# A change to a kernel

A Trainium2 kernel in raw Bass. Each change is traced through the code before it is run; then its result is given, and at the end why.

## The inputs

From the reference program:

~~~python
kernel_name = 'mk_pixart_resid_d4_seqx_r8_5deb8b'
~~~

The reference program's inputs, by name, type and shape:

~~~text
x: float32 [4, 512, 128]
ctx_1024: float32 [4, 77, 128]
condB_tau: float32 [4]
fside_BxS2_0: float32 [4, 77]
condB_pt: float32 [4]
_lenS2: int32 [4]
L0_xcond_Wq: float32 [128, 128]
L0_xcond_bq: float32 [128]
L0_xcond_Wk: float32 [128, 128]
L0_xcond_bk: float32 [128]
L0_xcond_Wv: float32 [128, 128]
L0_xcond_bv: float32 [128]
L0_xcond_Wo: float32 [128, 128]
L0_xcond_bo: float32 [128]
L0_ffn_router_w: float32 [128, 16]
L0_ffn_router_b: float32 [16]
L0_ffn_w1: float32 [16, 128, 256]
L0_ffn_b1: float32 [16, 256]
L0_ffn_w2: float32 [16, 256, 128]
L0_ffn_b2: float32 [16, 128]
L1_xcond_Wq: float32 [128, 128]
L1_xcond_bq: float32 [128]
L1_xcond_Wk: float32 [128, 128]
L1_xcond_bk: float32 [128]
L1_xcond_Wv: float32 [128, 128]
L1_xcond_bv: float32 [128]
L1_xcond_Wo: float32 [128, 128]
L1_xcond_bo: float32 [128]
L1_ffn_Wr: float32 [128, 8]
L1_ffn_br: float32 [8]
L1_ffn_W1: float32 [8, 128, 256]
L1_ffn_b1: float32 [8, 256]
L1_ffn_W2: float32 [8, 256, 128]
L1_ffn_b2: float32 [8, 128]
L2_xcond_W_a: float32 [128, 128]
L2_xcond_W_c: float32 [128, 256]
L2_ffn_in_proj_w: float32 [384, 128]
L2_ffn_in_proj_b: float32 [384]
L2_ffn_out_w: float32 [128, 128]
L2_ffn_out_b: float32 [128]
L2_ffn_ln1_g: float32 [128]
L2_ffn_ln1_b: float32 [128]
L2_ffn_router_w: float32 [8, 128]
L2_ffn_router_b: float32 [8]
L2_ffn_w1: float32 [8, 128, 128]
L2_ffn_b1: float32 [8, 128]
L2_ffn_w2: float32 [8, 128, 128]
L2_ffn_b2: float32 [8, 128]
L2_ffn_ln2_g: float32 [128]
L2_ffn_ln2_b: float32 [128]
L3_xcond_Wq: float32 [128, 128]
L3_xcond_bq: float32 [128]
L3_xcond_Wk: float32 [128, 128]
L3_xcond_bk: float32 [128]
L3_xcond_Wv: float32 [128, 128]
L3_xcond_bv: float32 [128]
L3_xcond_Wo: float32 [128, 128]
L3_xcond_bo: float32 [128]
L3_ffn_gate_w: float32 [16, 128]
L3_ffn_gate_bias: float32 [16]
L3_ffn_w1: float32 [16, 64, 128]
L3_ffn_w2: float32 [16, 128, 64]
L3_ffn_w3: float32 [16, 64, 128]
L3_ffn_ws1: float32 [64, 128]
L3_ffn_ws2: float32 [128, 64]
L3_ffn_ws3: float32 [64, 128]
~~~

## The kernel

This version passes the check below. Parts that the changes do not touch are left out, as marked.

~~~python
import functools
from contextlib import ExitStack
import numpy as np
import concourse.bass as bass
from concourse import mybir
from concourse.alu_op_type import AluOpType as ALU
F32 = mybir.dt.float32
BF16 = mybir.dt.bfloat16
U32 = mybir.dt.uint32
I32 = mybir.dt.int32
ACT = mybir.ActivationFunctionType
AX = mybir.AxisListType
P = 128
NB = 4
SQ = 512
TPB = SQ // P
NT = NB * TPB
SK = 77
CK = NB * SK
NH = 16
DK = P // NH
NG = 4
HPG = NH // NG
PAIRS = NH // 2
EPS = 1e-5
ATT_SCALE = float(np.float32(1.0) / np.sqrt(np.float32(DK)))
BIG = 1e30
POOL_FROM = 2
WINDOW, DEV_POW, MASKED = 16.0, 128.0, 1e9
PLACES = {
    0: {"M0": (0, 0, 0), "M1": (1, 0.7, 0), "M2": (2, 2, 0), "M3": (3, 3, 0), "MT": (5, 3, 7),
        "front": (1, 0, 3), "R": (2, 4, 5), "CT": (7, 6, 7), "Q": (2, 2, 3), "stats+": (0, 6, 0),
        "norm+": (0, 7, 0), "front+": (2, 0, 3), "stats": (1, 0, 0), "norm": (0, 1, 0)},
    2: {"M0": (0, 0, 0), "M1": (1, 1, 0), "M2": (2, 2, 0), "M3": (5, 5, 2), "MT": (7, 5, 7),
        "front": (1, 0, 2), "R": (2, 3, 3), "CT": (7, 6, 7), "Q": (2, 3, 3), "stats+": (2, 7, 2),
        "norm+": (0, 7, 0), "front+": (0, 0, 1), "stats": (0, 0, 0), "norm": (0, 1, 0)},
    5: {"front": (0, 0, 1), "R": (5, 5, 5), "CT": (7, 6, 7), "M0": (0, 0, 0), "M1": (1, 0, 0),
# ... lines 38 to 46 stand in the diff
    2: {("norm", 0): (0, 0.5, 0), ("front", 0): (1.2, 0, 1.5), ("R", 0): (2.5, 2.5, 3), ("rank", 0): (3.5, 0, 0),
        ("slots", 0): (0, 3.5, 0), ("stats", 1): (0, 7.1, 0)},
    3: {("norm", 1): (0, 0.1, 0), ("front", 1): (0.5, 0, 1), ("R", 1): (1.5, 1.5, 2), ("rank", 1): (2.5, 0, 0),
        ("slots", 1): (0, 2.5, 0), ("stats", 2): (0, 3.2, 0), ("norm", 2): (0, 3.4, 0), ("ends", 0): (6.5, 3.6, 0),
        ("front", 2): (5.5, 0, 5.5), ("rows", 0): (0, 5.5, 0), ("values", 0): (0, 5.6, 0), ("R", 2): (7.2, 7.2, 7), ("rank", 2): (7.6, 0, 0),
        ("slots", 2): (0, 7.6, 0)},
}
FIRST_PLACES = [((0, 0, 0), "Q", 0, 1), ((0, 0.5, 0), "stats", 0, 3), ((1, 0, 1), "front", 0, 2), ((3, 3, 0), "M0", 0, 1),
                ((4, 4, 0), "M1", 0, 1), ((2, 2.5, 2), "Q", 0, 2), ((5, 5, 0), "M2", 0, 1), ((6, 6, 0), "M3", 0, 1),
                ((7, 6.5, 7), "MT", 0, 1), ((0, 7, 0), "norm", 0, 3)]
LATE_PLACES = {
    (2, 0): [((0, 2.5, 0), "combine0", 1, 2), ((3, 3, 0), "M0", 2, 1), ((4, 4, 0), "M1", 2, 1), ((5, 5, 0), "M2", 2, 1),
             ((6, 6, 0), "M3", 2, 1), ((7, 6, 7), "MT", 2, 1), ((0, 7, 0), "combine1", 1, 2), ((0, 7.1, 0), "stats", 2, 2)],
    (2, 1): [((0, 0.5, 0), "norm", 2, 2), ((3, 0, 3), "front", 2, 2), ((4, 4.5, 4), "Q", 2, 2), ((0, 5.5, 0), "combine0", 1, 3),
             ((0, 5.6, 0), "combine1", 1, 3), ((0, 5.7, 0), "stats", 2, 3), ((7.1, 7.1, 0), "M0", 2, 2), ((0, 7.2, 0), "norm", 2, 3),
             ((7.3, 7.3, 0), "M1", 2, 2), ((7.4, 0, 7.4), "front", 2, 3), ((7.5, 7.5, 0), "M2", 2, 2), ((7.6, 7.9, 7.6), "Q", 2, 3),
             ((7.7, 7.7, 0), "M3", 2, 2), ((7.8, 7.8, 7.8), "MT", 2, 2)],
    (2, 2): [((3, 3.5, 0), "M0", 2, 3), ((4, 4.2, 0), "M1", 2, 3), ((5, 5, 0), "M2", 2, 3), ((6, 6, 0), "M3", 2, 3),
             ((7, 6.5, 7), "MT", 2, 3)],
}
BETWEEN = ((2, 1), (2, 3))
SORTED_PLACES = {
    2: {("stats", 0): (0, 0.1, 0), ("norm", 0): (0, 0.5, 0), ("front", 0): (2, 0, 2), ("stats", 1): (0, 3.1, 0),
        ("norm", 1): (0, 4.1, 0), ("front", 1): (5, 0, 5), ("R", 0): (7, 7.9, 7.9)},
    3: {("rank", 0): (0, 0, 0), ("slots", 0): (0, 0.2, 0), ("stats", 2): (0, 5.2, 0)},
}
EPILOGUE = {0: (3.5, 7, 7), (0, 3): (0.2, 3, 3), 2: (3.5, 5, 6), (2, 1): (0.9, 6, 6), (2, 2): (0.2, 2, 3), (2, 3): (0.5, 5, 5),
            6: (3.5, 7, 7), 7: (3.5, 8, 8)}
ATTN, ROUTED, SORTED, LOCAL, MHA, GLU = "attn", "routed", "sorted", "local", "mha", "glu"
LAYERS = [ATTN, ROUTED, ATTN, SORTED, LOCAL, MHA, ATTN, GLU]
NL = len(LAYERS)
ATTN_NO = {0: 0, 2: 1, 6: 2}
EXPERTS = {1: 16, 3: 8, 5: 8, 7: 16}
HIDDEN_CHUNKS = {1: 2, 3: 2, 5: 1}
GLU_PAIRS = 9
HALVES = 2
HT_TILES = NT // HALVES
SLOT_TILES = {3: HT_TILES + EXPERTS[3] - 1}
QUADS = {L: [range(t, min(t + TPB, n)) for t in range(0, n, TPB)] for L, n in SLOT_TILES.items()}
TOPK = 4
R_TILES = HT_TILES * TOPK + EXPERTS[1] - 1
R_REGION = HT_TILES * P + P
R_QUADS = [range(t, min(t + TPB, R_TILES)) for t in range(0, R_TILES, TPB)]
R_STEPS = HALVES * len(R_QUADS)
def r_quad(n):
    h, q = divmod(n, len(R_QUADS))
# ... lines 93 to 125 left out
class Slots:
    def __init__(self, made, read):
        self.made, self.read = made, read
# ... lines 129 to 138 left out
    def before(self, job):
        slot, n = self.where[job]
        return (self.read[slot], n - 1) if n > 1 else None
# ... lines 142 to 144 left out
    def is_read(self, job):
        slot, n = self.where[job]
        return self.read[slot], n
    def bank(self, job):
        return BANK[self.where[job][0]]
def build(nc, A, out):
    with ExitStack() as ctx:
# ... lines 152 to 155 left out
        PS = ctx.enter_context(nc.psum_tensor("psum_all", [P, 8, 512], F32))
# ... lines 157 to 172 left out
        w1[7], w3_7, w2[7] = (arena[:, 1152 * j:1152 * j + 1152].rearrange("p (e c) -> p e c", e=GLU_PAIRS)
# ... lines 174 to 184 left out
        stats = sb("stats", [P, TPB, 6])
# ... lines 186 to 230 left out
        r16 = sb("r16", [P, 4, TPB, 16])
# ... lines 232 to 238 left out
        GATED = GLU_PAIRS - 1
# ... lines 240 to 376 left out
        s_rsw = sem("routed_weight_args_ready")
        s_rse = sem("routed_weight_exps_ready")
        s_rsc = [sem(f"routed_rows_scattered{b}") for b in range(NB)]
        s_rxs = [sem(f"routed_rows_loaded{r}") for r in range(4)]
        s_rw1 = sem("first_weights_copied")
        s_rys = [sem(f"routed_values_stored{r}") for r in range(2)]
        s_rga = [sem(f"routed_values_gathered{x}") for x in range(NT // 2)]
        s_rcmb = sem("routed_values_combined")
        s_sc = [sem(f"rows_scattered{h}") for h in range(HALVES)]
        s_xs = [sem(f"sorted_rows_loaded{r}") for r in range(2)]
        s_ys = [sem(f"sorted_values_stored{r}") for r in range(2)]
        s_ga = [sem(f"values_gathered{b}") for b in range(NB)]
        units = [(L, b) for L in range(NL) for b in range(NB)]
        attn_units = [(L, b) for L, b in units if LAYERS[L] == ATTN]
        n_attn = {u: i for i, u in enumerate(attn_units)}
        moe_units = [(L, b) for L, b in units if LAYERS[L] in (MHA, GLU)]
        n_moe = {u: i for i, u in enumerate(moe_units)}
        def epilogue(u):
            return EPILOGUE.get(u, EPILOGUE.get(u[0]))
        def steps_of(L):
            return PAIRS if LAYERS[L] == ATTN else GLU_PAIRS if LAYERS[L] == GLU else EXPERTS[L]
        def following(u):
            L, b = u
            if b < NB - 1:
                return (L, b + 1)
            return (L + 1, 0) if L + 1 < NL and LAYERS[L + 1] not in (ROUTED, SORTED, LOCAL, MHA) else None
        def routed_ahead(u):
            L, b = u
            return (7, (b + 2) % NB) if (L, b) >= (6, 2) and (L, b) < (7, 2) else None
        def ahead(u, n):
            L, b = u
            v = (L, b + n) if b + n < NB else (L + 1, b + n - NB)
            return v if v[0] < NL and LAYERS[v[0]] == ATTN else None
        def plan(u, engine):
            L, b = u
            todo = []
            which = ("pe", "dve", "act").index(engine)
            if u == (0, 0):
                return sorted([(at[which], *x) for at, *x in FIRST_PLACES], key=lambda x: x[0])
            if u in LATE_PLACES:
                todo = [(at[which], *x) for at, *x in LATE_PLACES[u]]
                if L + 1 < NL and LAYERS[L + 1] == SORTED:
                    todo += [(at[which], stage, L + 1, n) for (stage, n), at in SORTED_PLACES.get(b, {}).items()]
                todo.sort(key=lambda x: x[0])
                return todo
            v = routed_ahead(u) if LAYERS[L] == GLU or following(u) == (7, 0) else following(u)
# ... lines 423 to 431 stand in the diff
            v = ahead(u, 3)
            if v:
                todo += [("stats", *v), ("norm", *v)]
            todo = [(PLACES[L][x[0] + "+" * (x[0] in ("stats", "norm", "front") and LAYERS[x[1]] == ATTN)][which], *x)
                    for x in todo]
            if L + 1 < NL and LAYERS[L + 1] in (ROUTED, SORTED):
                places = ROUTED_PLACES if LAYERS[L + 1] == ROUTED else SORTED_PLACES
                todo += [(at[which], stage, L + 1, n) for (stage, n), at in places.get(b, {}).items()]
            todo.sort(key=lambda x: x[0])
            return todo
        BEFORE = ([(stage, 0, 0) for stage in ("keys", "stats", "blocks", "norm", "values", "front", "Q", "split", "M0", "M1")]
                  + [("stats", 0, 1)] + [(stage, 0, 0) for stage in ("M2", "M3", "MT")]
                  + [(stage, 0, 1) for stage in ("norm", "front")] + [("stats", 0, 2), ("norm", 0, 2)])
        norms = [("in", L, b) for stage, L, b in BEFORE if stage == "stats"]
        for L, b in units:
            if LAYERS[L] == SORTED:
                if b == 0:
                    norms += [("in", L, NB - 1)]
                continue
            if LAYERS[L] == ROUTED:
                if b == 0:
                    norms += [("in", L, NB - 1), ("in", L + 1, 0), ("in", L + 1, 1)]
                continue
            if LAYERS[L] == LOCAL:
                if b == 0:
                    norms += [("in", L, 0), ("in", L, 1), ("in", L, 2), ("in", L + 1, 0), ("in", L, 3), ("in", L + 1, 1),
                              ("in", L + 1, 2), ("in", L + 1, 3)]
                continue
            if LAYERS[L] == MHA and b == 0:
                norms += [("ln1", L, c) for c in range(NB)]
            norms += [("in", *v) for _, stage, *v in plan((L, b), "dve")
                      if stage == "stats"]
            if LAYERS[L] == MHA:
                norms.append(("ln2", L, b))
        n_in = {x[1:]: i + 1 for i, x in enumerate(x for x in norms if x[0] == "in")}
        QD = [nc.dram_tensor(f"q_parts{u}", (P, 3, SQ), BF16, kind="Internal").ap() for u in range(1, len(attn_units))]
        def once(u):
            return u if u < 8 else u - 4
        def t1_placed(eng, u):
            eng.wait_ge(s_t1[once(u)], 16 * (12 if u < 1 else 3 if u < 8 else 6))
        def t2_placed(eng, u):
            eng.wait_ge(s_t2[once(u)], 16 * (12 if u < 1 else 3 if u < 8 else 6))
        def q_parts_free(eng, u):
            if u < 1:
                t1_placed(eng, u)
                t2_placed(eng, u)
# ... lines 478 to 486 left out
        def glu_summed(eng, n):
            b, p = divmod(n, GLU_PAIRS)
            if p < GLU_PAIRS - 1:
                eng.wait_ge(s_yglu, (GLU_PAIRS - 1) * b + p + 1)
# ... lines 491 to 494 left out
        def _(pe):
# ... lines 496 to 527 left out
            def project_q(L, b):
                have(("T", L, b))
                k = start(("Q", L, b), WIDE if (L, b) in BETWEEN else SMALL)
                finish(("Q", L, b), pe.matmul(PS[:, k, :], wattn[:, ATTN_NO[L], 0, :], XT[:, b, :],
# ... lines 532 to 552 left out
            def attn_unit(L, b, hook):
# ... lines 554 to 573 left out
                for p in range(PAIRS):
# ... lines 575 to 588 left out
                    hook(p, early=True)
# ... lines 590 to 593 left out
                    hook(p)
# ... lines 595 to 601 left out
            def route(L, b):
# ... lines 603 to 605 left out
                k = start(("R", L, b), SMALL)
# ... lines 607 to 609 left out
                finish(("R", L, b), mm)
            def turn_combine(L, b):
                n = n_moe[L, b]
                pe.wait_ge(s_cw, n + 1)
                k = start(("CT", L, b), SMALL)
# ... lines 615 to 617 left out
                finish(("CT", L, b), mm)
            def moe_unit(L, b, hook):
# ... lines 620 to 630 left out
                have(("CT", L, b))
# ... lines 632 to 636 left out
                for e in range(E):
# ... lines 638 to 648 left out
                    hook(e)
            def glu_unit(L, b, hook):
# ... lines 651 to 658 left out
                for p in range(GLU_PAIRS):
                    if p + 2 < GLU_PAIRS:
# ... lines 661 to 663 left out
                    pe.wait_ge(s_gated, GLU_PAIRS * b + p + 1)
                    for i in range(TPB):
                        mm = pe.matmul(PS[:, k, 128 * i:128 * i + 128], gl[:, (GLU_PAIRS * b + p) % 3, 1, 128 * i:128 * i + 128],
                                       w2[7][:, p, :], start=(p == 0 and i == 0), stop=(p == GLU_PAIRS - 1),
                                       skip_group_check=True)
                    if p == GLU_PAIRS - 1:
# ... lines 670 to 672 left out
                    hook(p)
# ... lines 674 to 783 left out
            def sorted_route(L, h):
# ... lines 785 to 787 left out
                k = start(("R", L, h), SMALL)
# ... lines 789 to 792 left out
                finish(("R", L, h), mm)
# ... lines 794 to 936 left out
            def stage_of(stage, L, b):
                if stage in ("stats", "norm", "blocks", "split", "slots", "rows", "combine0", "combine1") or (stage == "values" and LAYERS[L] == ROUTED):
# ... lines 939 to 950 left out
                elif stage == "R" and LAYERS[L] == SORTED:
# ... lines 952 to 954 left out
                elif stage == "Q" and (L, b) != (0, 1):
                    project_q(L, b)
                elif stage == "Q":
# ... lines 958 to 960 left out
                elif stage == "R":
                    route(L, b)
                elif stage == "CT":
# ... lines 964 to 968 left out
            for n, (L, b) in enumerate(units):
# ... lines 970 to 975 left out
                todo = plan((L, b), "pe")
                prev = units[n - 1] if n and LAYERS[units[n - 1][0]] == ATTN else None
                end = epilogue((L, b))
                def hook(step, early=False):
                    if prev and step == end[1] and L == 6 and not early:
                        attn_out(*prev)
                    for at, stage, *v in todo:
                        if int(at) != step:
                            continue
                        if (LAYERS[L] == ATTN and stage[0] == "M" and stage != "MT"
                                and not ((L, b) in LATE_PLACES and step == PAIRS - 1)):
                            max_scores(*v, int(stage[1]), range(NG // 2) if early else range(NG // 2, NG))
                        elif not early:
                            stage_of(stage, *v)
                    if early:
                        return
                    if prev and step == end[1] and L != 6:
                        attn_out(*prev)
                    if step == 1 and (L, b) == (5, 0):
                        keys(2)
                    if step == 1 and (L, b) == (5, 2):
                        values(2)
                {ATTN: attn_unit, MHA: moe_unit, GLU: glu_unit}[LAYERS[L]](L, b, hook)
        @block.vector
        def _(dve):
# ... lines 1001 to 1003 left out
            def link(ins):
                j = stage[0]
                count[j] += 1
                ins.then_inc(s_dve[j], 1)
                dve.wait_ge(s_dve[j], count[j])
# ... lines 1009 to 1011 left out
            def read(job, ins):
                ins.then_inc(slots.is_read(job)[0], 1)
            def settled(job):
                dve.wait_ge(*slots.is_read(job))
            def norm_stats(which, L, b, src):
# ... lines 1017 to 1019 left out
                for i in range(TPB):
                    ins = dve.bn_stats(stats[:, i, :], src[:, i, :])
                link(ins)
                for i in range(TPB):
                    ins = dve.bn_aggr(mv[:, n % 2, i, :], stats[:, i, :])
# ... lines 1025 to 1063 left out
            def keys(a):
                k = made(("K", a))
                read(("K", a), dve.tensor_scalar(kf[:, :], PS[:, k, 0:CK], col(f"bk{a}"), None, ALU.add))
# ... lines 1067 to 1085 left out
            def values(a):
# ... lines 1087 to 1096 left out
                read(("V", a), ins)
                settled(("V", a))
                dve.engine_nop().then_inc(s_v2, 1)
            def split_q(L, b):
                u = n_attn[L, b]
                q = qparts
                settled(("Q", L, b))
# ... lines 1104 to 1109 left out
            def max_scores(L, b, i):
# ... lines 1111 to 1113 left out
                for g in range(NG):
                    job = ("M", L, b, i, g)
                    k = made(job)
                    read(job, dve.tensor_reduce(nmx[:, u % 2, i, HPG * g:HPG * g + HPG],
# ... lines 1118 to 1127 left out
            def join_heads(L, b):
# ... lines 1129 to 1134 left out
                read(jb, dve.scalar_tensor_tensor(att[:, 3, :], PS[:, k, :], high, att[:, 1, :], ALU.mult, ALU.add))
            def divide_heads(L, b):
# ... lines 1137 to 1140 left out
                for x in range(2):
                    ins = dve.reciprocal(inv[:, :, x, :], sums[:, :, 1 - x, :, 0])
                link(ins)
                link(dve.transpose(att[:, 2, :], inv[:, :, :, :].rearrange("p n x s -> p n (x s)").unsqueeze(3).to_broadcast([P, SQ // 32, 4, DK])))
                dve.tensor_tensor(att[:, 5, :], att[:, 3, :], att[:, 2, :], ALU.mult).then_inc(s_prod, 1)
            def add_out(L, b):
                k = made(("O", L, b))
                dve.wait_ge(s_bo, n_attn[L, b] + 1)
                x = tiles(X, b)
                read(("O", L, b), dve.tensor_tensor(x, PS[:, k, :].rearrange("p (i d) -> p i d", i=TPB), x, ALU.add))
                settled(("O", L, b))
            def spread(ap, n):
                return ap.unsqueeze(len(ap.shape)).to_broadcast(list(ap.shape) + [n])
            def over(ap, n):
                return ap.unsqueeze(1).to_broadcast([ap.shape[0], n] + list(ap.shape[1:]))
            def top(values, n=16):
                for i in range(TPB):
                    ins = dve.max(v8[:, i, :], values[:, i, 0:n])
                link(ins)
                for i in range(TPB):
                    ins = dve.max_index(i8[:, i, :], v8[:, i, :], values[:, i, 0:n])
                link(ins)
                link(dve.tensor_copy(if8[:, :, :], i8[:, :, :]))
            def chosen(dst, K, n):
                io = const("iota16")[:, 0:n]
                for i in range(TPB):
                    ins = dve.tensor_tensor(oh[:, i, 0:K, 0:n], over(io, K), spread(if8[:, i, 0:K], n), ALU.is_equal)
                link(ins)
                for i in range(TPB):
                    ins = dve.tensor_reduce(dst[:, i, :], oh[:, i, 0:K, 0:n].rearrange("p k e -> p e k"), AX.X, ALU.add)
                link(ins)
            def logits_of(L, b):
                k = made(("R", L, b))
                E = EXPERTS[L]
                z = PS[:, k, 0:16 * TPB].rearrange("p (i e) -> p i e", i=TPB)[:, :, 0:E]
                read(("R", L, b), dve.tensor_tensor(lg[:, :, 0:E], z, over(row(f"rb{L}"), TPB), ALU.add))
                settled(("R", L, b))
                return lg[:, :, 0:E]
            def route_mha(L, b):
                E = EXPERTS[L]
                n = n_moe[L, b]
                z = logits_of(L, b)
                top(z, E)
                yield
                link(dve.tensor_tensor(r1[:, 2, :], if8[:, :, 0], if8[:, :, 1], ALU.max))
                dve.tensor_tensor(tiles(C, b)[:, :, 0:E], over(const("iota16")[:, 0:E], TPB), spread(r1[:, 2, :], E),
                                  ALU.is_equal).then_inc(s_cw, 1)
                dve.wait_ge(s_cw, n + 1)
            def route_glu(L, b):
                n = n_moe[L, b]
# ... lines 1191 to 1196 stand in the diff
                yield
                kg = r16[:, 2, :, 0:4]
                chosen(kg, 2, 4)
                kb = r16[:, 2, :, 4:8]
                link(dve.tensor_scalar(kb, kg, BIG, BIG, ALU.mult, ALU.subtract))
                sm = r16[:, 3, :, :]
                for i in range(TPB):
                    ins = dve.tensor_tensor(sm[:, i, :].rearrange("p (g e) -> p g e", g=4),
                                            s[:, i, :].rearrange("p (g e) -> p g e", g=4), spread(kg[:, i, :], 4), ALU.mult)
                link(ins)
                for i in range(TPB):
                    v = sm[:, i, :].rearrange("p (g e) -> p g e", g=4)
                    ins = dve.tensor_tensor(v, v, spread(kb[:, i, :], 4), ALU.add)
                link(ins)
                yield
                top(sm)
                yield
                mask = r16[:, 2, :, :]
                chosen(mask, 4, 16)
                dve.tensor_tensor(tiles(C, b), sig, mask, ALU.mult).then_inc(s_cw, 1)
                dve.wait_ge(s_cw, n + 1)
            def moe_unit(L, b, hook):
                dst = H5 if L == 5 else X
                E = EXPERTS[L]
                k = made(("B2", L, b))
                d = tiles(dst, b)
                read(("B2", L, b), dve.tensor_tensor(d, PS[:, k, :].rearrange("p (i d) -> p i d", i=TPB), d, ALU.add))
                last = ("B2", L, b)
                for e in range(E):
                    k = made(("Y", L, b, e))
                    settled(last)
                    for i in range(TPB):
                        t = TPB * b + i
                        ins = dve.scalar_tensor_tensor(dst[:, t, :], PS[:, k, 128 * i:128 * i + 128],
                                                       C[:, t, e:e + 1], dst[:, t, :], ALU.mult, ALU.add)
                    last = ("Y", L, b, e)
                    read(last, ins)
                    hook(e)
                settled(last)
                if L == 5:
                    x = tiles(X, b)
                    norm_stats("ln2", L, b, d)
                    link(dve.tensor_tensor(x, x, over(row("ln2_b"), TPB), ALU.add))
                    link(norm_scaled("ln2", L, b, d, tiles(XN, b), row("ln2_g"), lambda i: X[:, TPB * b + i, :], x))
            def small(t, a, n):
                return t.rearrange("p a b c -> p (a b c)")[:, a:a + n] if len(t.shape) == 4 else t.rearrange("p a b -> p (a b)")[:, a:a + n]
# ... lines 1243 to 1262 left out
            def routed_slots(L, b):
# ... lines 1264 to 1275 left out
                read(job, ins)
                settled(job)
                link(dve.tensor_tensor(oh[:, :, :, :], onehots(b), pos.unsqueeze(2).to_broadcast([P, TPB, TOPK, 16]), ALU.mult))
                slot = small(r16, 64 + 16 * b, 16)
                link(dve.tensor_reduce(slot, oh[:, :, :, :].rearrange("p i k e -> p (i k) e"), AX.X, ALU.add))
                dve.tensor_copy(r_slot_x[:, b, :], slot).then_inc(s_rslot, 1)
            def routed_ends(L, h):
# ... lines 1283 to 1285 left out
                step, ended = (small(r16, 16 * x, 16) for x in range(2))
# ... lines 1287 to 1301 left out
            def routed_value_slots(L, h):
                base = small(C, 208, 16)
                first, shift = (small(r16, 16 * x, 16) for x in (2, 3))
# ... lines 1305 to 1307 left out
                for b in (2 * h, 2 * h + 1):
                    link(dve.tensor_tensor(moved, onehots(b).rearrange("p i k e -> p (i k) e"), over(shift, 16), ALU.mult))
                    link(dve.tensor_reduce(first, moved, AX.X, ALU.add))
                    dve.tensor_tensor(r_slot_y[:, b, :], first, small(r16, 64 + 16 * b, 16), ALU.add).then_inc(s_rsloty, 1)
                dve.wait_ge(s_rsloty, 2 * h + 2)
            def routed_rows(L, h):
                job = ("TE", L, h)
                k = made(job)
                read(job, dve.tensor_copy(r_row[0:1, h, :, :], PS[0:1, k, 0:256].rearrange("p (x j) -> p x j", x=2)[:, :, 0:48]))
                settled(job)
            def routed_weights(L, b):
# ... lines 1319 to 1321 left out
                link(dve.reciprocal(r1[:, 3, :], r1[:, 2, :]))
# ... lines 1323 to 1334 left out
            def routed_values(n):
# ... lines 1336 to 1339 left out
                read(("RY", n), dve.tensor_copy(RYS[:, n % 2, 0:m, :], PS[:, k, 0:128 * m].rearrange("p (i d) -> p i d", i=m)))
# ... lines 1341 to 1385 left out
            def sorted_route(L, h):
                E = EXPERTS[L]
                k = made(("R", L, h))
                small = r16[:, :, :, :].rearrange("p a b c -> p (a b c)")
# ... lines 1390 to 1392 left out
                read(("R", L, h), dve.tensor_tensor(z, PS[:, k, 0:64].rearrange("p (i e) -> p i e", i=HT_TILES),
                                                    over(row(f"rb{L}"), HT_TILES), ALU.add))
                settled(("R", L, h))
# ... lines 1396 to 1405 left out
            def sorted_slots(L, h):
# ... lines 1407 to 1414 left out
                pos = r16[:, 3, :, :].rearrange("p a b -> p (a b)").rearrange("p (i e) -> p i e", i=HT_TILES)
# ... lines 1416 to 1420 left out
                read(("P", L, h), dve.tensor_tensor(pos, rank[:, 0:HT_TILES, :], over(base, HT_TILES), ALU.add))
# ... lines 1422 to 1430 left out
            def sorted_weights(L, h):
# ... lines 1432 to 1435 left out
                link(dve.reciprocal(weight_of[:, h, :], few))
# ... lines 1437 to 1448 left out
            def sorted_values(L, h, q):
# ... lines 1450 to 1454 left out
                read(("SY", L, h, q), dve.tensor_copy(YS[:, n % 2, 0:m, :],
                                                      PS[:, k, 0:128 * m].rearrange("p (i d) -> p i d", i=m)))
            def sorted_add(L, h, some):
                dve.wait_ge(s_ga[2 * h + some[0] // TPB], 16 * TPB)
                for i in some:
                    t = HT_TILES * h + i
                    ins = dve.scalar_tensor_tensor(X[:, t, :], XN[:, t, :], weight_of[:, h, i:i + 1], X[:, t, :], ALU.mult, ALU.add)
                link(ins)
            def sorted_layer(L):
                prev = (L - 1, NB - 1)
                first, values = functools.partial(sorted_first_weights, L), functools.partial(sorted_values, L)
                dve.wait_ge(s_w[f"m{L}"], 16 * 2)
                first(0, 0)
                join_heads(*prev)
                divide_heads(*prev)
                add_out(*prev)
                front_apply(L, 2)
                front_stats(L, NB - 1)
                first(0, 1)
                sorted_weights(L, 0)
                front_apply(L, NB - 1)
                first(0, 2)
                values(0, 0)
                first(0, 3)
                sorted_route(L, 1)
                values(0, 1)
                sorted_slots(L, 1)
                values(0, 2)
                first(1, 0)
                values(0, 3)
                first(1, 1)
                window_prep()
                sorted_weights(L, 1)
                gauss_context()
                sorted_add(L, 0, range(0, TPB))
                front_stats(L + 1, 0)
                first(1, 2)
                values(1, 0)
                sorted_add(L, 0, range(TPB, 2 * TPB))
                front_apply(L + 1, 0)
                front_stats(L + 1, 1)
                first(1, 3)
                values(1, 1)
                front_apply(L + 1, 1)
                values(1, 2)
                values(1, 3)
                local_scores(L + 1, 0)
                local_scores(L + 1, 1)
# ... lines 1503 to 1509 stand in the diff
                    k = made(("H", L, b, p))
                    if n >= 3:
                        glu_summed(dve, n - 3)
                    if p < GATED:
                        read(("H", L, b, p), dve.tensor_tensor(gl[:, x, 0, :], PS[:, k + 1, :], gl[:, x, 0, :], ALU.mult))
                        settled(("H", L, b, p))
                        if p % 4 == 0:
                            dve.wait_ge(s_gate[p // 4], 32 * (b + 1))
                        dve.tensor_tensor(gl[:, x, 1, :], gates[b % 2][p // 4][:, p % 4, :], gl[:, x, 0, :], ALU.mult).then_inc(s_gated, 1)
                    else:
# ... lines 1520 to 1526 stand in the diff
            def window_prep():
                pt = row("pt")
                st, en, lf = lrow[:, 0, :], lrow[:, 1, :], lrow[:, 2, :]
                link(dve.tensor_copy(lf, leni[:, :]))
                link(dve.tensor_scalar(st, pt, WINDOW, 0.0, ALU.subtract, ALU.max))
                link(dve.tensor_scalar(lrow[:, 3, :], pt, WINDOW, None, ALU.add))
                link(dve.tensor_tensor(en, lrow[:, 3, :], lf, ALU.min))
                io = const("iota77")
                for b in range(NB):
                    ins = dve.tensor_scalar(negm[:, b, :], io, st[:, b:b + 1], None, ALU.is_ge)
                link(ins)
                for b in range(NB):
                    ins = dve.scalar_tensor_tensor(keep[:, b, :], io, en[:, b:b + 1], negm[:, b, :], ALU.is_le, ALU.mult)
                link(ins)
                link(dve.tensor_scalar(negm[:, :, :], keep[:, :, :], MASKED, MASKED, ALU.mult, ALU.subtract))
                link(dve.tensor_scalar(gau[:, 0, :], row("pt", SK), const("iota_col", SK), None, ALU.subtract))
                dve.tensor_tensor(gau[:, 1, :], gau[:, 0, :], gau[:, 0, :], ALU.mult).then_inc(s_lg, 1)
            def gauss_context():
                dve.wait_ge(s_ge, 1)
                for b in range(NB):
                    ins = dve.tensor_scalar(Gc[:, b, :], ctxN[:, b, :], gau[:, 2, b:b + 1], None, ALU.mult)
                ins.then_inc(s_gc, 1)
            def local_scores(L, b):
                k = made(("LS", b))
                s = LS[:, b, :, :]
                read(("LS", b), dve.tensor_tensor(s, PS[:, k, 0:TPB * SK].rearrange("p (i s) -> p i s", i=TPB),
                                                  over(keep[:, b, :], TPB), ALU.mult))
                settled(("LS", b))
                link(dve.tensor_tensor(s, s, over(negm[:, b, :], TPB), ALU.add))
                link(dve.tensor_reduce(r1[:, 0, :], s, AX.X, ALU.max))
                dve.tensor_tensor(s, s, spread(r1[:, 0, :], SK), ALU.subtract).then_inc(s_ls, 1)
            def local_probs(L, b):
                s = LS[:, b, :, :]
                dve.wait_ge(s_lx, b + 1)
                link(dve.tensor_reduce(r1[:, 1, :], s, AX.X, ALU.add))
                link(dve.reciprocal(r1[:, 2, :], r1[:, 1, :]))
                dve.tensor_tensor(s, s, spread(r1[:, 2, :], SK), ALU.mult).then_inc(s_lp, 1)
            def local_add(L, b):
                dve.wait_ge(*slots.is_read(("LO", b)))
                x = tiles(X, b)
                link(dve.tensor_tensor(x, tiles(XN, b), x, ALU.add))
            def local_layer(L):
                sorted_add(L - 1, 1, range(0, TPB))
                front_stats(L, 2)
                local_add(L, 0)
                local_add(L, 1)
# ... lines 1573 to 1590 left out
            def mha_layer(L):
                for b in range(NB):
                    k = made(("QKV", b, 0))
                    read(("QKV", b, 0), dve.tensor_tensor(QKV[:, b, 0, :], PS[:, k, 0:3 * P], row("in_b"), ALU.add))
# ... lines 1595 to 1613 left out
                def probs(j):
# ... lines 1615 to 1617 left out
                    link(dve.reciprocal(rs, sm))
# ... lines 1619 to 1645 left out
                for b in range(NB):
# ... lines 1647 to 1649 left out
                    read(("AO", b), dve.tensor_tensor(h, PS[:, k, :].rearrange("p (i d) -> p i d", i=TPB), tiles(XN, b), ALU.add))
# ... lines 1651 to 1658 left out
            def stage_of(stage, L, b):
                if stage == "stats":
                    front_stats(L, b)
                elif stage == "norm":
# ... lines 1663 to 1675 left out
                elif stage == "R" and LAYERS[L] == ROUTED:
                    routed_route(L, b)
                elif stage == "R" and LAYERS[L] == SORTED:
# ... lines 1679 to 1693 left out
                elif stage == "split" or (stage == "Q" and (L, b) != (0, 0)):
                    split_q(L, b)
                elif stage == "Q":
# ... lines 1697 to 1699 left out
                elif stage == "R":
                    routing[:] = [{MHA: route_mha, GLU: route_glu}[LAYERS[L]](L, b)]
                    next(routing[0], None)
                elif stage != "CT":
# ... lines 1704 to 1717 left out
            for n, (L, b) in enumerate(units):
# ... lines 1719 to 1725 left out
                todo = plan((L, b), "dve")
                prev = units[n - 1] if n and LAYERS[units[n - 1][0]] == ATTN else None
                if prev:
                    join_heads(*prev)
                    end = epilogue((L, b))
                    todo = sorted(todo + [(end[0], "divide", *prev)], key=lambda x: x[0])
                def hook(step):
                    if prev and step == end[2]:
                        add_out(*prev)
                    if routing:
                        next(routing[0], None)
                    for at, *x in todo:
                        if int(at) == step:
                            stage_of(*x)
                    if step == 1 and (L, b) == (5, 0):
                        keys(2)
                    if step in (0, 1, 2) and (L, b) == (5, 1):
                        key_block(step)
                    if step == 1 and (L, b) == (5, 2):
                        values(2)
                if LAYERS[L] == ATTN:
                    for p in range(PAIRS):
                        hook(p)
                else:
                    {MHA: moe_unit, GLU: glu_unit}[LAYERS[L]](L, b, hook)
        @block.scalar
        def _(act):
            def made(job):
                act.wait_ge(*slots.is_made(job))
                return slots.bank(job)
            def read(job, ins):
                ins.then_inc(slots.is_read(job)[0], 1)
            def move(job, dst, src):
                k = made(job)
                read(job, nc.scalar.copy(dst, src(k)))
            def front(L, b):
                move(("T", L, b), XT[:, b, :], lambda k: PS[:, k, :])
            def make_q(L, b):
                u = n_attn[L, b]
                k = made(("Q", L, b))
                act.wait_ge(s_tau, 1)
                if u:
                    act.wait_ge(s_q3, u)
                    q_parts_free(act, u - 1)
                scale, bias = tscale[:, 0, b:b + 1], tscale[:, 1 + ATTN_NO[L], b:b + 1]
                nc.scalar.activation(qf[:, :], PS[:, k, :], ACT.Identity, bias=bias, scale=scale)
                read(("Q", L, b), nc.scalar.activation(qparts[:, 0, :], PS[:, k, :], ACT.Identity, bias=bias, scale=scale))
            def place_max(L, b):
                u = n_attn[L, b]
                k = made(("MT", L, b))
                nc.scalar.copy(T2[96:128, u % QS, 0, :], PS[0:2 * NH, k, :]).then_inc(s_mx, 1)
                read(("MT", L, b), nc.scalar.copy(T2[96:128, u % QS, 1:NG, :],
                                                  PS[0:2 * NH, k, :].unsqueeze(1).to_broadcast([2 * NH, NG - 1, SQ])))
            def attn_unit(L, b, hook):
                u = n_attn[L, b]
                for p in range(PAIRS):
                    k = made(("S", L, b, p))
                    if PAIRS * u + p >= ES:
                        values_summed(act, PAIRS * u + p - ES)
                    read(("S", L, b, p), nc.scalar.activation(Eexp[:, (PAIRS * u + p) % ES, :, :], PS[0:SK, k:k + 2, :], ACT.Exp))
                    hook(p)
            def part_heads(L, b):
                u = n_attn[L, b]
                k = made(("PV", L, b, 0))
                if u:
                    act.wait_ge(*slots.is_read(("PV", *attn_units[u - 1], 1)))
                nc.scalar.mul(att[:, 0, :], PS[:, k, :], const("high_rows"))
                read(("PV", L, b, 0), nc.scalar.mul(att[:, 1, :], PS[:, k, :], const("low_rows")))
            def route(L, b):
                E = EXPERTS[L]
# ... lines 1796 to 1803 stand in the diff
                E, NC = EXPERTS[L], HIDDEN_CHUNKS[L]
                for e in range(E):
                    if b == 0 and e == 1:
                        turn_combine(L, 0)
                    k = made(("H", L, b, e))
                    n = E * b + e
                    if n >= HS:
                        act.wait_ge(*slots.is_made(("Y", L, (n - HS) // E, (n - HS) % E)))
                    for c in range(NC):
                        ins = nc.scalar.activation(hT[:, n % HS, c, :], PS[:, k + c, :], ACT.Relu if L == 3 else ACT.Gelu,
                                                   bias=col(f"b1_{L}", NC * e + c))
# ... lines 1815 to 1827 stand in the diff
                move(("E4",), Eloc, lambda k: PS[:, k, 0:CK])
            def local_exps(L, b):
                act.wait_ge(s_ls, b + 1)
                nc.scalar.activation(LS[:, b, :, :], LS[:, b, :, :], ACT.Exp).then_inc(s_lx, 1)
            def turn_local(L, b):
                move(("LT", b), LPT[0:SK, b, :], lambda k: PS[0:SK, k, :])
            def local_context(L, b):
                move(("LC", b), local_ctx[:, b, :], lambda k: PS[:, k, :])
            def local_out(L, b):
                k = made(("LO", b))
                read(("LO", b), nc.scalar.activation(XN[:, TPB * b:TPB * b + TPB, :],
                                                     PS[:, k, :].rearrange("p (i d) -> p i d", i=TPB), ACT.Tanh))
            def routed_exps(L, b):
                act.wait_ge(s_rsw, b + 1)
                nc.scalar.activation(r_weight[:, 1, b, :], r_weight[:, 0, b, :], ACT.Exp).then_inc(s_rse, 1)
            r_regs = [act.alloc_register(f"act_expert{i}") for i in range(TPB)]
            def routed_turn(n):
                w = 128 * len(r_quad(n)[1])
                if n >= 2:
                    act.wait_ge(*slots.is_made(("RH", n - 2)))
                move(("RX", n), RXT[:, n % 2, 0:w], lambda k: PS[:, k, 0:w])
            def routed_hidden(n):
                h, some = r_quad(n)
                k = made(("RH", n))
                if some[0] == 0:
                    act.wait_ge(*slots.is_read(("TE", 1, h)))
                if n >= 2:
                    act.wait_ge(*slots.is_made(("RY", n - 2)))
                regs = r_regs[0:len(some)]
                act.reg_load(regs, r_row[0:1, h, 1, some[0]:some[-1] + 1])
                at = [act.snap(r, min_val=0, max_val=(EXPERTS[1] - 1) * 256) for r in regs]
                first = COLS["b1_1"][0]
                for i in range(len(some)):
                    for c in range(2):
                        a = 256 * i + 128 * c
                        ins = nc.scalar.activation(RHT[:, n % 2, a:a + 128], PS[:, k + a // 512, a % 512:a % 512 + 128], ACT.Gelu,
                                                   bias=cols[:, first + c:first + 31 + c][:, bass.ds(at[i] // 128, 1)])
                read(("RH", n), ins)
            def routed_store(n):
                h, some = r_quad(n)
                m = len(some)
                act.wait_ge(*slots.is_read(("RY", n)))
                act.dma_start(RYD[h][P * some[0]:P * some[0] + P * m, :].rearrange("(t p) d -> p t d", p=P), RYS[:, n % 2, 0:m, :]
                             ).then_inc(s_rys[n % 2], 16)
            def routed_layer(L):
                early = len(R_QUADS) + 2
                def first_of_next():
# ... lines 1875 to 1891 left out
            def sorted_exps(L, h):
                act.wait_ge(s_sw, h + 1)
                c = C[:, :, :].rearrange("p a b -> p (a b)")
                nc.scalar.activation(c[:, 64:128], c[:, 0:64], ACT.Exp).then_inc(s_se, 1)
# ... lines 1896 to 1901 left out
            def sorted_hidden(L, h, q):
# ... lines 1903 to 1916 left out
                read(("SH", L, h, q), ins)
# ... lines 1918 to 1964 left out
            def mha_layer(L):
                for j in range(TPB):
# ... lines 1967 to 1971 left out
                    nc.scalar.activation(sc, sc, ACT.Exp, scale=ATT_SCALE).then_inc(s_e5, 1)
                for b in range(NB):
                    k = made(("AT", b // 2))
                    ins = nc.scalar.copy(hT[:, b % HS, b // HS, :], PS[:, k + b % 2, :])
                    if b % 2:
                        read(("AT", b // 2), ins)
                move(("T2", L, 0), XT[:, 0, :], lambda k: PS[:, k, :])
            def stage_of(stage, L, b):
                if stage == "front":
                    move(("T2" if LAYERS[L] == MHA else "T", L, b), XT[:, b, :], lambda k: PS[:, k, :])
                elif stage == "R" and LAYERS[L] in (ROUTED, SORTED):
                    (routed_exps if LAYERS[L] == ROUTED else sorted_exps)(L, b)
                elif stage == "Q":
# ... lines 1985 to 1987 left out
                elif stage == "R":
                    route(L, b)
                elif stage == "CT":
# ... lines 1991 to 1994 left out
            for u in range(QS):
                ins = nc.scalar.activation(T1[96:128, u, :, :], some, ACT.Identity, scale=0.0, bias=1.0)
            ins.then_inc(s_pick, 1)
            for x in BEFORE:
                stage_of(*x)
                if x[0] == "Q":
# ... lines 2001 to 2005 left out
            for n, (L, b) in enumerate(units):
# ... lines 2007 to 2021 left out
                todo = plan((L, b), "act")
                prev = units[n - 1] if n and LAYERS[units[n - 1][0]] == ATTN else None
                def hook(step):
                    for at, *x in todo:
                        if int(at) == step:
                            stage_of(*x)
                    if step == 5 and LAYERS[L] == ATTN:
                        part_heads(L, b)
                {ATTN: attn_unit, MHA: moe_unit, GLU: glu_unit}[LAYERS[L]](L, b, hook)
# ... lines 2031 to 2176 left out
        def _(sp):
# ... lines 2178 to 2304 left out
            def spread_gates(b):
                if b >= 2:
                    sp.wait_ge(s_gated, GLU_PAIRS * (b - 1))
                sp.wait_ge(*slots.is_read(("CT", 7, b)))
# ... lines 2309 to 2343 left out
def lay_out(i):
# ... lines 2345 to 2356 left out
    for L in (0, 1, 3):
# ... lines 2358 to 2362 left out
    for L, n, k1, k2, kb in ((1, 0, "w1", "w2", "b2"), (3, 1, "W1", "W2", "b2")):
# ... lines 2364 to 2382 left out
    for n in (1, 3):
        w = np.concatenate([f[f"L3_ffn_w{n}"].reshape(16 * 64, P).T, f[f"L3_ffn_ws{n}"].T, pad], 1)
        A[f"w{n}_7"] = w.reshape(P, GLU_PAIRS, P)
    w = np.concatenate([f["L3_ffn_w2"].transpose(0, 2, 1).reshape(16 * 64, P), f["L3_ffn_ws2"].T, pad.T], 0)
    A["w2_7"] = w.reshape(GLU_PAIRS, P, P).transpose(1, 0, 2)
# ... lines 2388 to 2408 left out
~~~

## The check

Each version is built for the chip and then run in the instruction-level simulator with its race detector on. The run must end, and the outputs must be finite and agree with the reference within bounds. A version can fail by a data race, a semaphore race, a deadlock, NaN or inf, wrong values, a read of memory that it has not written, or a refusal by the build. The simulator fills memory that was never written with NaN and refuses most reads of bytes that still belong to an earlier tile.

## Change 1, to the kernel above

~~~diff
--- before.py
+++ after.py
@@ -38,9 +38,9 @@
         "M2": (2, 1, 0), "M3": (4, 3, 1), "MT": (4, 3, 6), "Q": (2, 3, 3), "stats+": (0, 3, 0),
         "norm+": (0, 7, 0), "front+": (0, 0, 2)},
     6: {"M0": (0, 0, 0), "M1": (1, 1, 0), "M2": (2, 2, 0), "M3": (3, 3, 0), "MT": (6, 3, 7),
-        "front": (2, 0, 3), "R": (3, 4, 4), "CT": (7, 6, 7), "Q": (2, 2, 3), "stats+": (0, 6, 0),
+        "front": (2, 0, 3), "R": (3, 4, 4), "CT": (1, 1, 1), "Q": (2, 2, 3), "stats+": (0, 6, 0),
         "norm+": (0, 7, 0), "front+": (1, 0, 2), "stats": (0, 0, 0), "norm": (0, 1, 0)},
-    7: {"front": (1, 1, 3), "R": (1, 3, 3), "CT": (7, 6, 8), "stats": (0, 0, 0), "norm": (0, 2, 0)},
+    7: {"front": (1, 1, 3), "R": (2, 3, 2), "CT": (1, 1, 1), "stats": (0, 0, 0), "norm": (0, 2, 0)},
 }
 ROUTED_PLACES = {
     1: {("stats", 0): (0, 7.1, 0)},
@@ -423,9 +423,11 @@
             if v:
                 todo += [(stage, *v) for stage in (("M0", "M1", "M2", "M3", "MT") if LAYERS[v[0]] == ATTN
                                                    else ("front", "R", "CT") if LAYERS[v[0]] == MHA
-                                                   else ("stats", "norm", "front", "R", "CT"))]
+                                                   else ("stats", "norm", "front", "R"))]
             if u == (6, 2):
-                todo += [(stage, *routed_ahead(u)) for stage in ("stats", "norm", "front", "R", "CT")]
+                todo += [(stage, *routed_ahead(u)) for stage in ("stats", "norm", "front", "R")]
+            if (6, 3) <= u <= (7, 2):
+                todo += [("CT", 7, 0 if u == (6, 3) else b + 1)]
             v = ahead(u, 2)
             if v:
                 todo += [(stage, *v) for stage in ("front", "Q")]
@@ -1191,6 +1193,9 @@
                 dve.wait_ge(s_cw, n)
                 dve.wait_ge(*slots.is_read(("R", L, b)))
                 sig, s = r16[:, 0, :, :], r16[:, 1, :, :]
+                if b < 2:
+                    link(dve.tensor_scalar(sig, sig, 1.0, None, ALU.add))
+                    link(dve.reciprocal(sig, sig))
                 link(dve.tensor_tensor(s, sig, over(row("rb7"), TPB), ALU.add))
                 link(dve.tensor_reduce(g8[:, :, 0:4], s.rearrange("p i (g e) -> p i g e", g=4), AX.X, ALU.max))
                 top(g8, 8)
@@ -1503,7 +1508,10 @@
                 local_probs(L + 1, 0)
                 local_probs(L + 1, 1)
             def glu_unit(L, b, hook):
-                for p in range(GLU_PAIRS):
+                for p in range(GLU_PAIRS + 1):
+                    if p == GLU_PAIRS:
+                        hook(p - 1)
+                        break
                     x = (GLU_PAIRS * b + p) % 3
                     n = GLU_PAIRS * b + p
                     dve.wait_ge(s_sil, n + 1)
@@ -1520,7 +1528,8 @@
                         read(("H", L, b, p), dve.tensor_tensor(gl[:, x, 1, :], PS[:, k + 1, :], gl[:, x, 0, :], ALU.mult))
                         settled(("H", L, b, p))
                         dve.sem_inc(s_gated, 1)
-                    hook(p)
+                    if p:
+                        hook(p - 1)
                 k = made(("Y", L, b))
                 x = tiles(X, b)
                 read(("Y", L, b), dve.tensor_tensor(x, PS[:, k, :].rearrange("p (i d) -> p i d", i=TPB), x, ALU.add))
@@ -1796,8 +1805,11 @@
                 if LAYERS[L] == GLU:
                     act.wait_ge(s_cw, n_moe[L, b])
                     k = made(("R", L, b))
-                    read(("R", L, b), nc.scalar.activation(r16[:, 0, :, :], PS[:, k, 0:16 * TPB].rearrange("p (i e) -> p i e", i=TPB),
-                                                           ACT.Sigmoid))
+                    z = PS[:, k, 0:16 * TPB].rearrange("p (i e) -> p i e", i=TPB)
+                    if b < 2:
+                        read(("R", L, b), nc.scalar.activation(r16[:, 0, :, :], z, ACT.Exp, scale=-1.0))
+                    else:
+                        read(("R", L, b), nc.scalar.activation(r16[:, 0, :, :], z, ACT.Sigmoid))
             def turn_combine(L, b):
                 move(("CT", L, b), cT[0:EXPERTS[L], b % 2, :], lambda k: PS[0:EXPERTS[L], k, :])
             def moe_unit(L, b, hook):
@@ -1815,13 +1827,17 @@
                     read(("H", L, b, e), ins)
                     hook(e)
             def glu_unit(L, b, hook):
-                for p in range(GLU_PAIRS):
+                for p in range(GLU_PAIRS + 1):
+                    if p == GLU_PAIRS:
+                        hook(p - 1)
+                        break
                     n = GLU_PAIRS * b + p
                     k = made(("H", L, b, p))
                     if n >= 3:
                         act.wait_ge(s_gated, n - 2)
                     nc.scalar.activation(gl[:, n % 3, 0, :], PS[:, k, :], ACT.Silu).then_inc(s_sil, 1)
-                    hook(p)
+                    if p:
+                        hook(p - 1)
             def gauss():
                 act.wait_ge(s_lg, 1)
                 nc.scalar.activation(gau[:, 2, :], gau[:, 1, :], ACT.Exp, scale=-1.0 / DEV_POW).then_inc(s_ge, 1)
~~~

### Trace

1. The diff, hunk by hunk.
 - `PLACES[6]["CT"]` goes from (7,6,7) to (1,1,1). `PLACES[7]["R"]` goes from (1,3,3) to (2,3,2), and `PLACES[7]["CT"]` from (7,6,8) to (1,1,1). `front` (1,1,3) and `norm` (0,2,0) of layer 7 stay.
 - `plan`: CT leaves the look-ahead list of layer 7 and is appended by its own rule in (6,3) to (7,2).
 - DVE `route_glu`: for b < 2, two linked in-place operations on `sig` = `r16[:, 0]`.
 - DVE `glu_unit`: `hook(p - 1)` runs after body p, and the last hook runs after the loop.
 - ACT `route`: Exp with scale -1.0 for b < 2, Sigmoid otherwise, into `r16[:, 0]` from the R bank.
 - ACT `glu_unit`: the same one-body delay of hooks, with `s_sil` and `gl` involved.

2. Which units get which CT. `(6, 3) <= u <= (7, 2)` adds CT(7,0) in (6,3), CT(7,1) in (7,0), CT(7,2) in (7,1) and CT(7,3) in (7,2). Each of the four occurs once. The look-ahead `v` is (7,0) in (6,2), (7,1) in (6,3), (7,2) in (7,0) and (7,3) in (7,1).

3. Does the PE get its combine weights for CT? `pe.wait_ge(s_cw, n + 1)` with n = 4 + b. For CT(7,0) it needs 5. R(7,0) starts on DVE at hook 4 of (6,2), and the three yields are consumed at hooks 5, 6 and 7, so `s_cw` gets its increment in (6,2). CT(7,1) needs 6, which comes in hook 7 of (6,3). CT(7,2) needs 7, from R(7,2) started at hook 3 of (7,0) and finished at hook 6. Each is produced a unit before its CT, provided that those units advance.

4. The sigmoid rewrite. ACT writes exp(-z); DVE waits `slots.is_read(("R", L, b))`, adds 1.0 and takes the reciprocal, each under `link`, which waits for the increment. That gives 1/(1+exp(-z)). The next ACT write of `r16[:, 0]` waits `act.wait_ge(s_cw, n_moe[L, b])`, which the previous route's final multiply by `sig` raises. Scale as an immediate is an ordinary ACTIVATE operand, as the Trainium skill states on ScalarE. Values and ordering hold here.

5. The delayed hooks, numbers for unit (7,0), b = 0, n = p. ACT order: Silu0; Silu1, hook 0; Silu2, hook 1; Silu3, hook 2; Silu4, hook 3; and so on. DVE order: body 0; body 1, hook 0; body 2, hook 1; body 3, hook 2. DVE body p begins with `dve.wait_ge(s_sil, n + 1)`, so body 3 needs `s_sil` at 4, which is Silu3. The last trip, p = 9, runs hook 8 and breaks, so all nine hooks run.

6. The todo lists of (7,0), by `which = ("pe", "dve", "act").index(engine)`. Inserted in the order stats, norm, front, R for (7,2), then CT for (7,1), and sorted stably by place.
 - PE: stats 0, norm 0, front 1, CT 1, R 2.
 - DVE: stats 0, front 1, CT 1, norm 2, R 3, plus the divide of the previous unit at 3.5.
 - ACT: stats 0, norm 0, CT 1, R 2, front 3.

7. Question: can ACT execute R at hook 2 before front at hook 3? ACT `route(7, 2)` does `k = made(("R", L, b))`, a wait on the PE's routing matmul for (7,2). That matmul takes the transposed rows of (7,2), and ACT `front` is what copies them: `move(("T2" if LAYERS[L] == MHA else "T", L, b), XT[:, b, :], ...)`. Before the change both had ACT place 3, with front inserted first, so the copy preceded the wait. Now the wait at hook 2 stands ahead of the copy at hook 3 in the one ACT stream. The opening lines of PE `route` (603 to 605) are left out; `project_q` prints the analogous `have(("T", L, b))`. A router that consumes `XT` must wait likewise, which closes a loop: ACT R waits for PE R, and PE R waits for ACT's front. This rests in part on lines not printed, so a second place is checked.

8. Question: does (7,0) even reach hook 2? ACT hook 1, after Silu2, holds CT(7,1). The printed `turn_combine` on ACT is `move(("CT", L, b), ...)`, which begins with `made(job)`, a wait for the PE's CT. The dispatch lines 1991 to 1994 are left out, but SP's `slots.is_read(("CT", 7, b))` needs some reader, and DVE's dispatch has `elif stage != "CT"`, leaving ACT.

9. PE hook 1 runs front(7,2) first, then CT(7,1), by the stable order of step 6. PE front transposes the normalised rows that DVE's norm(7,2) produces, so it waits for that norm, placed at DVE hook 2. DVE hook 2 now follows body 3, which needs Silu3. Silu3 on ACT follows hook 1, which waits for CT(7,1). The cycle is ACT CT wait, PE CT behind PE front, DVE norm behind body 3, Silu3 behind ACT hook 1. In the version before, norm came after body 2 and ACT's CT stood at place 8, so Silu3 was issued with nothing in the way.

10. Could anything break the cycle? PE at p = 1 has already issued H for pair 3 (`if p + 2 < GLU_PAIRS`), so H is not the shortage. Silu3 needs `s_gated` at 1, which body 0 gives. Both are satisfied, and ACT simply does not reach Silu3 because its queue is in program order. Each engine has one instruction stream, so no reordering helps.

11. Remaining places. In (6,3) the PE has CT at 1 before front at 2, ACT has CT at 1, front at 3 and R at 4, and DVE steps there do not wait on Silu; the order is sound in the printed lines. Where SP calls `spread_gates` lies in left-out lines and is not judged. The lifetime of `cT[..., b % 2]` against the gate DMAs is likewise not shown.

12. Weighing. The value changes of steps 3 and 4 hold. Two separate waiting cycles stand in unit (7,0), both independent of timing: the CT and norm cycle of steps 8 and 9 is met first, at ACT hook 1, and the R before front inversion of step 7 would stop ACT at hook 2 even without it. No printed increment releases either. The forecast is that PE, ACT and DVE stop for ever in the first GLU unit.

Verdict before the run: it deadlocks (chance of passing: 3 in 100).

### Result

The version deadlocked.

~~~text
DeadlockException: Deadlock detected!
simulate(): machine quiescent with 8 timeline(s) still parked — deadlock:
  Core 0: ACT waits for PE, PE waits for DVE, DVE waits for ACT.
  Core 0: ACT is stuck at I-13766 (TensorCopy, kernel.py:1769): made_small0 (Sem102) is 179 and must be >= 180. PE I-6190 (Matmult, kernel.py:618) would add 1, but comes 9 instructions after I-6180, where PE is stuck; 3 more instructions would add to it.
  Core 0: PE is stuck at I-6180 (EventSemaphore, just before kernel.py:512): normed_ready (Sem133) is 30 and must be >= 31. DVE I-10195 (TensorScalarPtr, kernel.py:1033) would add 1, but comes 7 instructions after I-10186, where DVE is stuck; 1 more instruction would add to it.
  Core 0: DVE is stuck at I-10186 (EventSemaphore, just before kernel.py:1522): silu_ready (Sem171) is 3 and must be >= 4. ACT I-13769 (Activation, kernel.py:1838) would add 1, but comes 2 instructions after I-13766, where ACT is stuck; 32 more instructions would add to it.
  Core 0: PL is stuck at I-14640 (TensorScalarPtr, kernel.py:2187): mean_var_ready (Sem130) is 39 and must be >= 40. DVE I-10328 (BNStatsAggregate, kernel.py:1026) would add 1, but comes 98 instructions after I-10186, where DVE is stuck.
  Core 0: SP is stuck at I-15872 (DMACopy, kernel.py:2325): read_small0 (Sem108) is 179 and must be >= 180. ACT I-13766 (TensorCopy, kernel.py:1769) would add 1, but ACT is stuck at it; 3 more instructions would add to it.
~~~

## Trying a fix

Steps 7 to 9 found it. ACT, waiting for `made_small0` 180, is at CT(7,1); PE, waiting for `normed_ready` 31, is at the earlier front(7,2); DVE, waiting for `silu_ready` 4, is before the norm. Front must follow CT on PE, yet precede R on ACT; one place entry does both.

~~~diff
--- before.py
+++ after.py
@@ -41,5 +41,5 @@
         "front": (2, 0, 3), "R": (3, 4, 4), "CT": (1, 1, 1), "Q": (2, 2, 3), "stats+": (0, 6, 0),
         "norm+": (0, 7, 0), "front+": (1, 0, 2), "stats": (0, 0, 0), "norm": (0, 1, 0)},
-    7: {"front": (1, 1, 3), "R": (2, 3, 2), "CT": (1, 1, 1), "stats": (0, 0, 0), "norm": (0, 2, 0)},
+    7: {"front": (2, 1, 2), "R": (2, 3, 2), "CT": (1, 1, 1), "stats": (0, 0, 0), "norm": (0, 2, 0)},
 }
 ROUTED_PLACES = {
~~~

PE now gives CT(7,1) at hook 1 with no wait on the norm, so ACT reaches Silu3, DVE runs body 3 and the norm, and front then R pass at hook 2 on PE and ACT. The order is the same in (7,1). PE's small-bank jobs change order, and the SP and Pool lines left out could hide a second wait or race on the earlier CT. That risk looks moderate. Chance of passing: 84 in 100.

The patched version passed the check.

The run confirms that the new places clear the cycle in (7,0) and that nothing hidden behind it fails the check; the patched version was not run on a chip.

The patch cures the fault. It keeps CT at 1 and R at 2 and gives up only PE's earlier place for front.

"Front must follow CT on PE" is too strong: DVE's norm at hook 1 would also open this cycle. ACT's move of front before R rests on the left-out PE lines 603 to 605, and no run tested it alone.

## Why change 1 failed

The rule comes from the code: each engine's waits run in stream order, so a wait can be met only if the chain of waits and queue positions behind its producer does not lead back to that same wait, or to a later place in the waiting engine's stream. A chain that ends at an instruction the engine has already passed is harmless, as when Silu3 waits for DVE's body 0.

The kernel before the change had ACT's CT at 8 and norm after body 2, so Silu3 stood behind no such wait. A chip would hang too: the Trainium skill's overview gives each engine its own stream, joined only by semaphores, and no increment can arrive.

The trace in hindsight. Steps 8 and 9 decided it.

One detail in step 2 is false: "The look-ahead `v` is (7,0) in (6,2)". There `following(u)` is (6,3), so `v` is (6,3); (7,0) comes from `if u == (6, 2)`. The conclusion is unaffected.

Step 8 rested partly on the left-out dispatch, and step 9 on the unprinted norm wait in PE front. The message settles both: ACT is stuck at the copy and PE on `normed_ready`.

Step 7's inversion of R before front rested on left-out PE lines and was not reached, since ACT stopped at hook 1. The patched version has ACT's front and R both at 2, with front inserted first, so it lacks the inversion. Step 11's (6,3) order was run through without a stop.

To carry over. When a change delays the hooks of a pipelined unit on some engines or moves a stage's places, list each engine's order of bodies and stages for one unit, and follow every wait through the queue positions of its producer to see whether it returns to the waiting engine at or after that wait.
